# A change to a kernel

A Trainium2 kernel in raw Bass. Each change is traced through the code before it is run; then its result is given, and at the end why.

## The inputs

The reference program's inputs, by name, type and shape:

~~~text
x: float32 [8, 256, 256]
ctx_1024: float32 [8, 256, 256]
mask_1x1xSxS2_ik0: int32 [1, 1, 256, 256]
L0_attn_Wq: float32 [256, 256]
L0_attn_bq: float32 [256]
L0_attn_Wk: float32 [256, 256]
L0_attn_bk: float32 [256]
L0_attn_Wv: float32 [256, 256]
L0_attn_bv: float32 [256]
L0_attn_Wo: float32 [256, 256]
L0_attn_bo: float32 [256]
L0_xattn_Wv: float32 [256, 256]
L0_xattn_bv: float32 [256]
L0_xattn_Wk: float32 [256, 256]
L0_xattn_bk: float32 [256]
L0_xattn_Wq: float32 [256, 256]
L0_xattn_bq: float32 [256]
L0_xattn_Wo: float32 [256, 256]
L0_xattn_bo: float32 [256]
L0_ffn_Wg: float32 [256, 8]
L0_ffn_W1: float32 [8, 256, 1024]
L0_ffn_b1: float32 [8, 1024]
L0_ffn_W2: float32 [8, 1024, 256]
L0_ffn_b2: float32 [8, 256]
~~~

## The kernel

This version passes the check below. Parts that the changes do not touch are left out, as marked.

~~~python
from contextlib import ExitStack
from functools import partial
import concourse.bass as bass
from concourse import mybir
F32 = mybir.dt.float32
F32R = mybir.dt.float32r
BF16 = mybir.dt.bfloat16
I32 = mybir.dt.int32
U32 = mybir.dt.uint32
ALU = mybir.AluOpType
ACT = mybir.ActivationFunctionType
AX = mybir.AxisListType
P = 128
NB = 8
S = 256
D = 256
# ... lines 17 to 19 left out
NE = 8
FF = 1024
FT = FF // P
TT = NB * S // P
EPS = 1e-5
MASKED = -(2.0 ** 120)
WEIGHTS = [(m, n) for m in ("attn", "xattn") for n in ("Wq", "Wk", "Wv", "Wo")]
# ... lines 27 to 34 stand in the diff
TA = 10
FIRST = -((NE * (P - 1) - 2 * TA * P) // P)
LAST = MAX_TILES + 1 - FIRST
PARTS = (slice(0, TA), slice(TA, TT))
LOCAL = (TA, TT)
# ... lines 40 to 42 left out
class Step:
# ... lines 44 to 50 left out
    def inside(self, count):
        return not isinstance(self.v, int) or 0 <= self.v < count
LAST_BATCH = Step((NB - 1) // 2, (NB - 1) % 2)
def pipeline(eng, count, lag, body, first):
    for n in range(first):
        body(Step(n // 2, n % 2))
    pairs = (count - first) // 2
    with eng.Fori(first // 2, first // 2 + pairs) as j:
        for u in range(2):
            body(Step(j, u))
    for n in range(first + 2 * pairs, count + lag):
        body(Step(n // 2, n % 2))
def wait_count(eng, sem, count, apart):
    if apart is not None and not isinstance(count, int):
# ... lines 65 to 68 left out
    eng.wait_ge(sem, count)
class Event:
    def __init__(self, sem, per=1, unit=1):
        self.sem, self.per, self.unit = sem, per, unit
    def at(self, inst):
        inst.then_inc(self.sem, self.unit)
    def wait(self, eng, step, k=None, apart=None):
        if isinstance(step.v, int) and step.v < 0:
            return
        n = self.per if k is None else k + 1
        wait_count(eng, self.sem, step.j * (2 * self.per * self.unit) + (step.u * self.per + n) * self.unit, apart)
class ParityDma:
# ... lines 81 to 84 left out
    def wait(self, eng, step, apart=None):
        if isinstance(step.v, int) and step.v < 0:
            return
        wait_count(eng, self.sems[step.p], step.j * (16 * self.per) + 16 * self.per, apart)
class RowsIn:
    def __init__(self, sems):
        self.sems = sems
    def at(self, inst, step):
        early = isinstance(step.v, int) and 2 <= step.v < 4
        inst.then_inc(self.sems[step.v if early else step.p], 16)
    def wait(self, eng, step, apart=None):
        if isinstance(step.v, int) and step.v < 4:
            if step.v >= 0:
                eng.wait_ge(self.sems[step.v], 16)
            return
        wait_count(eng, self.sems[step.p], step.j * 16, apart)
def build(nc, inputs, out):
    with ExitStack() as ctx:
        run(Core(nc, inputs, out, ctx))
class Core:
    def __init__(self, nc, t, out, ctx):
        self.nc, self.t, self.out, self.ctx = nc, t, out, ctx
# ... lines 107 to 112 stand in the diff
def event(core, name, per=1):
    return Event(sem(core, name), per)
def dma_event(core, name, per=1):
    return ParityDma([sem(core, f"{name}{i}") for i in range(2)], per)
def run(core):
    nc, t = core.nc, core.t
    core.psum = [core.ctx.enter_context(nc.psum_tensor(f"bank{i}", [P, 512], F32)) for i in range(8)]
    top = nc.sbuf_usable_end
    core.base = (nc.sbuf_base + 63) // 64 * 64
    core.cursor = core.base
    core.top = top
# ... lines 124 to 133 left out
    for name, (engine, setup, finish) in programs.items():
        @engine
        def _(eng, name=name, setup=setup, finish=finish):
# ... lines 137 to 140 left out
            pipeline(eng, MAX_TILES, MOE_LAG, lambda it: experts(core, name, eng, it), first=UNROLLED)
            finish(core, eng)
def buffer(core, name, free, dt=F32, parts=P):
    size = {F32: 4, F32R: 4, BF16: 2, I32: 4, U32: 4}[dt]
# ... lines 145 to 147 left out
    handle = core.nc.alloc_sbuf_tensor_at(name, [parts, *free], dt, offset=core.cursor, align_bytes=32)
    core.cursor += (n * size + 31) // 32 * 32
    assert core.cursor <= core.top, (name, core.cursor, core.top)
    return handle
def plan_memory(core):
    top = core.top // 32 * 32
    places = top - NE * PLACE * 4
    def place(x):
        return places + x * PLACE * 4
    plan_shared(core)
    zone = core.cursor
    plan_late(core)
    late_end = core.cursor
    plan_early(core)
# ... lines 162 to 168 stand in the diff
    core.cursor = zone
    plan_late_experts(core, late_end)
    assert core.cursor <= places
    core.cursor = places
    core.experts_w = buffer(core, "experts_w", [NE * PLACE], F32R)
def plan_shared(core):
    sb = partial(buffer, core)
    core.ident = sb("ident", [P])
    core.ones = sb("ones", [P])
    core.x2_at = core.cursor
    core.x2 = sb("x2", [TT, D])
    core.logits = sb("logits", [TT, NE])
    core.gate_w = sb("gate_w", [KT, NE])
# ... lines 182 to 188 stand in the diff
    core.rstd = sb("rstd", [3, KT])
    core.minus_half = sb("minus_half", [KT])
    core.neg_ksq = sb("neg_ksq", [KT])
    core.r_den = sb("r_den", [KT])
    core.bias_col = {k: sb("bias_" + "_".join(k), [KT])
                     for k in (("attn", "bq"), ("attn", "bk"), ("attn", "bv"), ("xattn", "bq"), ("xattn", "bk"))}
def plan_late(core):
    sb = partial(buffer, core)
    core.w = {}
    core.tr_hi, core.tr_lo = [None] * 3, [None] * 3
    core.tr_hi[2], core.tr_lo[2] = sb("tr_hi2", [KT, S], F32R), sb("tr_lo2", [KT, S], F32R)
    core.w["xattn", "Wo"] = (sb("xattnWoh", [KT, D], F32R), sb("xattnWol", [KT, D], F32R))
    core.xn_ffn = sb("xn_ffn", [KT, D])
    core.xf_t = sb("xf_t", [KT, S])
def plan_early(core):
    sb = partial(buffer, core)
    core.neg_half = sb("neg_half", [P])
    for i in range(2):
        core.tr_hi[i], core.tr_lo[i] = sb(f"tr_hi{i}", [KT, S], F32R), sb(f"tr_lo{i}", [KT, S], F32R)
    for n in ("q", "p"):
        core.hi[n], core.lo[n] = sb(n + "_hi", [KT, S], F32R), sb(n + "_lo", [KT, S], F32R)
    core.hi["v"], core.lo["v"] = sb("v_hi", [KT, VCOLS], F32R), sb("v_lo", [KT, VCOLS], F32R)
# ... lines 211 to 213 left out
    core.bias_row = {k: sb("bias_" + "_".join(k), [D])
                     for k in (("attn", "bo"), ("xattn", "bv"), ("xattn", "bo"))}
def plan_even_stacks(core):
    sb = partial(buffer, core)
    core.q_stack, core.k_stack, core.v_aug = ([sb(f"{n}0", shape, dt), None] for n, shape, dt in (
        ("q_stack", [KT, H // KT, S], F32R), ("k_stack", [H // KT, S], F32R), ("v_aug", [KT, H, 32], F32)))
    core.hi["k"], core.lo["k"] = sb("k_hi", [KT, S], F32R), sb("k_lo", [KT, S], F32R)
def plan_odd_stacks(core):
    sb = partial(buffer, core)
    core.q_stack[1] = sb("q_stack1", [KT, H // KT, S], F32R)
    core.k_stack[1] = sb("k_stack1", [H // KT, S], F32R)
    core.v_aug[1] = sb("v_aug1", [KT, H, 32])
    core.exp_ring = sb("exp_ring", [8, 2, S])
    core.heads_t = sb("heads_t", [4, S])
    core.heads = sb("heads", [KT, D])
    core.value_bias = core.heads[:, 0, :].rearrange("p (m n) -> p m n", m=KT)
    core.ident_bf = sb("ident_bf", [P], BF16)
    core.mask_q = sb("mask_q", [KT, S], BF16)
    core.mask_k = sb("mask_k", [KT, S], BF16)
    core.max_hi = sb("max_hi", [S], F32R)
    core.max_lo = sb("max_lo", [S], F32R)
    core.one_rows = core.max_hi[0:1, :]
    core.row_max = sb("row_max", [KT, H])
    core.r_heads = sb("r_heads", [KT, H])
    for n in ("cq", "ck"):
        core.hi[n], core.lo[n] = sb(n + "_hi", [KT, S], F32R), sb(n + "_lo", [KT, S], F32R)
    core.ctx_in = sb("ctx_in", [KT, D])
    core.xn = sb("xn", [KT, D])
    core.xn_cross = sb("xn_cross", [KT, D])
    core.x1 = sb("x1", [KT, D])
    core.full = sb("full", [KT, S])
    core.mask_int = core.full[:, :, :].bitcast(I32)
    core.q_sq, core.k_sq = sb("q_sq", [KT, S]), sb("k_sq", [KT, S])
    core.prob = sb("prob", [KT, S])
def plan_late_experts(core, late_end):
    sb = partial(buffer, core)
    core.hid_hi = [sb(f"hid_hi{i}", [FT, P], F32R) for i in range(2)]
    core.y = [sb(f"y{i}", [D]) for i in range(2)]
    start = core.cursor
    row_hot, tile_vals = sb("row_hot", [count(1), P], F32R), sb("tile_vals", [count(1), 3, *col_shape(1)], F32R)
    end, core.cursor = core.cursor, start
    core.filler = sb("filler", [2, NE // 2, P])
    assert core.cursor <= end
    core.cursor = start + KT * S * 4
    assert core.cursor == late_end
    core.b1_rows = sb("b1_rows", [P])
    more = [sb(f"slots_in{i}", [D]) for i in range(2, 4)]
    more_now = [sb(f"gather_now{i}", [1], U32) for i in range(2, 4)]
    assert core.cursor <= end
    core.cursor = end
    core.b1_cols = sb("b1_cols", [NE * FT])
    core.b2_row = sb("b2_row", [NE * D])
    core.slots_in = [sb(f"slots_in{i}", [D]) for i in range(2)] + more
    core.slots_t = [sb(f"slots_t{i}", [KT, P]) for i in range(2)]
    core.b1_tile = [sb(f"b1_tile{i}", [FT]) for i in range(2)]
    core.gather_now = [sb(f"gather_now{i}", [1], U32) for i in range(2)] + more_now
    core.scatter_now = [sb(f"scatter_now{i}", [1], U32) for i in range(2)]
    core.iota_f = sb("iota_f", [P])
    core.iota_p = sb("iota_p", [TT], I32)
    core.token_f = sb("token_f", [TT])
    core.strict = sb("strict", [P])
    core.choice = sb("choice", [TT, 2])
    core.onehot = sb("onehot", [2, TT, NE])
    core.both = sb("both", [TT, NE])
    start = core.cursor
    core.totals = sb("totals", [TT, NE])
    core.within = sb("within", [TT, NE])
    core.running = [sb(f"running{i}", [TT, NE]) for i in range(2)]
    end, core.cursor = core.cursor, start
    core.cmp_tiles = sb("cmp_tiles", [LAST, NE - 1])
    core.jumps = sb("jumps", [LAST, NE - 1])
    assert core.cursor <= end
    core.cursor = start
    core.tmp = sb("tmp", [3, COLS[1] + 1])
    assert core.cursor <= end
    core.cursor = start
    core.iota_i = sb("iota_i", [P], I32)
    core.cursor = end
    core.rank = sb("rank", [TT, NE])
    core.picked = sb("picked", [2, TT, NE])
    core.slot = sb("slot", [2, TT])
    core.slot_int, core.tile_int, core.row_int = (sb(n, [2, TT], I32) for n in ("slot_int", "tile_int", "row_int"))
    core.slot_tile = sb("slot_tile", [2, TT])
    core.slot_row = sb("slot_row", [2, TT])
    core.first_count = sb("first_count", [NE])
    core.cmp_count = sb("cmp_count", [NE, 16])
    core.own_tiles = sb("own_tiles", [NE])
    core.tiles_of = [sb(f"tiles_of{i}", [NE]) for i in range(2)]
    core.taken_to = sb("taken_to", [NE])
    core.taken = sb("taken", [NE])
    core.jump = sb("jump", [NE])
    core.expert_f = sb("expert_f", [LAST])
    core.loads_f = sb("loads_f", [LAST])
    core.col_f = sb("col_f", [LAST])
    core.delta = sb("delta", [TT])
    core.ex = sb("ex", [TT])
    core.one_plus = sb("one_plus", [TT])
    core.weight = sb("weight", [2, TT])
    core.weight_hi, core.weight_lo = sb("weight_hi", [2, TT], F32R), sb("weight_lo", [2, TT])
    core.local_hot = [sb(f"local_hot{g}", [count(g), LOCAL[g]]) for g in range(2)]
    core.local_vals = [sb(f"local_vals{g}", [3, count(g), LOCAL[g]]) for g in range(2)]
    core.table = [sb("table0", [3, COLS[0]]), sb("table1", [3, COLS[1] + 1])]
    core.gather_idx = [sb(f"gather_idx{g}", [COLS[g] + g], U32) for g in range(2)]
    core.scatter_idx = [core.gather_idx[0], sb("scatter_idx1", [COLS[1] + 1], U32)]
    core.spare = sb("spare", [COLS[1] + 1])
    core.first_ids = sb("first_ids", [NE])
    core.total_count = sb("total_count", [NE])
    core.filler_row = sb("filler_row", [2, NE])
    core.slot_weight = [sb(f"slot_weight{g}", [COLS[g] + g]) for g in range(2)]
    start = core.cursor
    w1_odd = sb("w1_now1", [KT, FF])
    core.hid_lo = [sb(f"hid_lo{i}", [FT, P], F32R) for i in range(2)]
    end, core.cursor = core.cursor, core.x2_at
    core.w1_now = [sb("w1_now0", [KT, FF]), w1_odd]
    core.hid = sb("hid", [FT, P])
    assert core.cursor <= core.x2_at + EARLY_BATCHES * KT * D * 4
    core.cursor = start
    core.row_hot = ([sb(f"row_hot{i}", [count(0), P], F32R) for i in range(2)], [row_hot])
    core.tile_vals = ([sb(f"tile_vals{i}", [count(0), 3, *col_shape(0)], F32R) for i in range(2)], [tile_vals])
    assert core.cursor <= end
    core.cursor = end
# ... lines 335 to 338 left out
def make_events(core):
# ... lines 340 to 342 left out
    for n in "x_first0 x_first1 x_rest consts_first consts_in weights weights_value weights_cross weights_last mask_in experts_b residual_early residual_out".split():
        E[n] = sem(core, n)
    for n in ("const_pool const_vec weights_split masks_ready neg_mask prior_pool stacks_zero "
              "value_ones value_bias bias_product value_t value_t_copied value_product value_hi value_lo output_bias").split():
        E[n] = sem(core, n)
    core.ctx_loaded = dma("ctx_loaded")
    core.q_stacked, core.k_stacked = dma("q_stacked", 6), dma("k_stacked", 6)
    core.m["stacked"] = dma("m_stacked", 2)
    core.xn_stored = dma("xn_stored")
    per = dict(
# ... lines 353 to 356 left out
        p_ctxT=1, p_ck=1, p_cv=1, p_max=1, p_headsT=2, p_hT=1, p_y2=1, p_xfT=1, p_gate=1,
# ... lines 358 to 362 left out
        x2=1, xfT=1, gate=1, best=4,
    )
    for n, k in per.items():
# ... lines 366 to 373 stand in the diff
    per = dict(gnow=1, snow=1, xT=1, slots_t=1, hid=2, h=2, hid_hi=2, hid_lo=1, b1t=1,
               out=1, y=2)
    for n, k in per.items():
        core.m[n] = ev("m_" + n, k)
def loads(core, eng, dst, src, sem):
    eng.dma_start(dst, src).then_inc(sem, 16)
def x2_of(core, b):
    return core.x2[:, bass.ds(b.v * KT, KT), :]
def setup_sync(core, e):
    t, E = core.t, core.E
    x_rows = t["x"].rearrange("b (t p) d -> p (b t) d", p=P)
    loads(core, e, core.x2[:, 0:KT, :], x_rows[:, 0:KT, :], E["x_first0"])
    for i, (m, n) in enumerate(WEIGHTS):
        if i == 2:
            loads(core, e, core.x2[:, KT:2 * KT, :], x_rows[:, KT:2 * KT, :], E["x_first1"])
        loads(core, e, raw_weight(core, i), t[f"L0_{m}_{n}"].rearrange("(k p) n -> p k n", p=P),
                   E[("weights", "weights_value", "weights_cross", "weights_last")[i // 2]])
def setup_constants(core, e):
    t, sem = core.t, core.E["consts_in"]
    for key in (("attn", "bv"), ("xattn", "bk"), ("xattn", "bq")):
        bias_columns(core, e, key, sem)
    for (m, n), dst in core.bias_row.items():
        row = t[f"L0_{m}_{n}"].rearrange("(a n) -> a n", a=1)
        loads(core, e, dst[:, :], row.partition_broadcast(P), sem)
    loads(core, e, core.gate_w[:, :, :], t["L0_ffn_Wg"].rearrange("(k p) n -> p k n", p=P), sem)
def bias_columns(core, e, key, sem):
    (m, n), dst = key, core.bias_col[key]
    with core.nc.allow_non_contiguous_dma("256 bias values, one per partition"):
        for k in range(KT):
# ... lines 403 to 406 left out
            loads(core, e, dst[:, k:k + 1], col, sem)
def raw_weight(core, i):
    return core.exp_ring[:, i, :, :]
def weight_pieces(core):
    pieces = []
    for key in SPLIT_WEIGHTS:
        raw, (hi, lo) = raw_weight(core, WEIGHTS.index(key)), core.w[key]
        if key in (("xattn", "Wq"), ("xattn", "Wk")):
            for k in range(KT):
                pieces.append((raw[:, k, :].rearrange("p (i c d) -> p c d i", c=KT, d=HD),
                               *(w[:, k, :].rearrange("p (c d i) -> p c d i", c=KT, d=HD) for w in (hi, lo))))
        else:
            pieces.append((raw, hi[:, :, :], lo[:, :, :]))
    return pieces
def setup_scalar(core, e):
    t, E = core.t, core.E
    mask = t["mask_1x1xSxS2_ik0"].rearrange("a b q k -> (a b q) k")
    loads(core, e, core.mask_int, mask.rearrange("(t p) k -> p t k", p=P), E["mask_in"])
# ... lines 425 to 428 left out
def setup_gpsimd(core, e):
# ... lines 430 to 444 left out
    for part, value in ((core.hi["v"], 1.0), (core.lo["v"], 0.0)):
# ... lines 446 to 473 left out
def split_weights(core, name, e, first, count, loads_sem, loads_count):
# ... lines 475 to 477 left out
    for i in range(first, first + count):
        raw, hi, lo = pieces[i]
        if name == "scalar":
            e.activation(hi, raw, ACT.Copy).then_inc(E["weights_split"], 1)
        elif name == "vector":
            e.wait_ge(E["weights_split"], i + 1)
            e.tensor_tensor(lo, raw, hi.bitcast(F32), ALU.subtract).then_inc(E["const_vec"], 1)
# ... lines 485 to 491 left out
def combine_values(core, name, e, part):
# ... lines 493 to 495 left out
    hi, lo = core.w["attn", "Wvo"]
# ... lines 497 to 519 left out
    elif name == "scalar":
# ... lines 521 to 523 left out
        elif part == 1:
            e.wait_ge(E["value_product"], 1)
            e.activation(hi[:, :, :], core.psum[3][:, :], ACT.Copy).then_inc(E["value_hi"], 1)
    elif name == "vector":
        if part == 1:
            e.wait_ge(E["value_hi"], 1)
            e.tensor_tensor(lo[:, :, :], core.psum[3][:, :], hi[:, :, :].bitcast(F32), ALU.subtract)\
                .then_inc(E["value_lo"], 1)
            e.wait_ge(E["consts_in"], 16 * 10)
            for m in range(KT):
                e.tensor_scalar(core.value_bias[:, m, :], core.ones[:, :], core.bias_col["attn", "bv"][:, m:m + 1],
                                None, ALU.mult).then_inc(E["value_bias"], 1)
        elif part == 2:
            e.wait_ge(E["bias_product"], 1)
            row = core.bias_row["attn", "bo"]
            e.tensor_tensor(row[:, :], core.psum[4][:, 0:D], row[:, :], ALU.add).then_inc(E["output_bias"], 1)
# ... lines 540 to 567 left out
def attention(core, name, eng, it):
# ... lines 569 to 571 left out
            fn(core, name, eng, b, it, *args)
    def scores(lag, *tiles):
        for n in tiles:
            at(lag, st_scores, n)
# ... lines 576 to 585 stand in the diff
        at(-1, st_normalise, 0)
        if it.v == -1:
            setup_constants(core, eng)
            core.e["p_q"].wait(eng, it.back(-1))
            rows = core.t["x"].rearrange("b (t p) d -> p (b t) d", p=P)
            loads(core, eng, core.x2[:, 2 * KT:, :], rows[:, 2 * KT:, :], core.E["x_rest"])
# ... lines 592 to 599 left out
    choosing, placing = it.v == NB, it.v == NB + 1
    if it.v == -1:
        first_iteration(core, name, eng, it)
        return
    if it.v > 0:
        at(0, st_rbf)
# ... lines 606 to 611 stand in the diff
    if it.v > 0:
        at(0, st_rbf_split)
    at(3, st_moments, 2)
    if choosing and name == "gpsimd":
        routing_gpsimd(core, eng)
    if choosing and name == "vector":
        memory_over(core, eng)
        routing_choice(core, eng, 0)
    if placing and name == "vector":
# ... lines 621 to 628 stand in the diff
        prefix_product(core, eng, 0)
    if placing and name == "tensor":
        table_product(core, eng, 0, 0)
    at(2, st_weighted, 0)
# ... lines 633 to 640 stand in the diff
        table_product(core, eng, 0, 1)
    if it.v == 0 and name == "tensor":
# ... lines 643 to 655 stand in the diff
    if choosing and name == "vector":
        routing_counts(core, eng, 0)
        first_tiles(core, eng)
    if placing and name == "tensor":
        table_product(core, eng, 0, 3)
        b1_transpose(core, eng)
    if placing and name == "vector":
# ... lines 663 to 665 left out
    scores(1, 4, 5)
    at(0, st_project, "cq")
    at(-1, st_transpose, "xnT")
    scores(1, 6)
# ... lines 670 to 675 stand in the diff
    at(-1, st_key_norms)
    at(2, st_weighted, 3)
    scores(1, 12, 13)
    at(3, st_router_transpose)
    at(2, st_heads_transposed)
    scores(1, 14, 15)
    at(3, st_router)
# ... lines 683 to 690 stand in the diff
        routing_slots(core, eng, 0)
        routing_table(core, eng, 0, 0)
def bank_free(eng, b, *readers):
    for event, back, k in readers:
# ... lines 695 to 697 left out
def st_moments(core, name, eng, b, it, n):
    stats, eps_done, rstd_done, done = (core.e[f"ln{n}{x}"] for x in ("_stats", "_eps", "_rstd", ""))
    if name == "vector":
        src = core.x1[:, :, :] if n == 1 else x2_of(core, b)
        if n == 0:
            if isinstance(b.v, int) and b.v < 2:
# ... lines 704 to 715 left out
    elif name == "gpsimd":
        stats.wait(eng, b, apart=core.apart)
        eps_done.at(eng.tensor_scalar(core.rstd[:, n, :], core.moments[:, n, :, 1], EPS, None, ALU.add))
        eps_done.wait(eng, b)
        rstd_done.at(eng.tensor_tensor(core.rstd[:, n, :], core.rstd[:, n, :], core.minus_half[:, :], ALU.pow))
def st_normalise(core, name, eng, b, it, n):
    rstd_done, done = core.e[f"ln{n}_rstd"], core.e[f"ln{n}"]
    if name == "vector":
# ... lines 724 to 733 left out
        for t in range(KT):
            done.at(eng.tensor_scalar(dst[:, t, :], src[:, t, :], core.moments[:, n, t, 0:1],
                                      core.rstd[:, n, t:t + 1], ALU.subtract, ALU.mult))
    elif name == "gpsimd" and n == 0:
        bias = core.bias_row["attn", "bo"][:, :].rearrange("p (o n) -> p o n", o=1).to_broadcast([P, KT, D])
        done.wait(eng, b)
        if isinstance(b.v, int) and b.v == 0:
            eng.wait_ge(core.E["output_bias"], 1)
        core.e["xb"].at(eng.tensor_tensor(x2_of(core, b), x2_of(core, b), bias, ALU.add))
# ... lines 743 to 752 left out
def st_transpose(core, name, eng, b, it, which):
# ... lines 754 to 757 left out
    done, hi, lo = (core.e[x] for x in (f"p_{which}", f"{which}_hi", f"{which}_lo"))
# ... lines 759 to 788 left out
    elif name == "vector":
        hi.wait(eng, b)
# ... lines 791 to 808 left out
def st_project(core, name, eng, b, it, which):
# ... lines 810 to 813 left out
    hi, lo = core.hi[which], core.lo[which]
    done, rounded, split = (core.e[x] for x in (f"p_{which}", f"{which}_hi", f"{which}_split"))
# ... lines 816 to 865 left out
    elif name == "sync" and which in ("ck", "cq"):
        split.wait(eng, b, apart=core.apart)
# ... lines 868 to 1098 left out
def st_heads_transposed(core, name, eng, b, it):
    for qt in range(KT):
# ... lines 1101 to 1115 left out
        elif name == "vector":
# ... lines 1117 to 1120 left out
            if qt == 0:
                core.e["p_hT"].wait(eng, b.back(1))
            scale = core.r_heads[:, qt, :].rearrange("p (h o) -> p h o", o=1).to_broadcast([P, H, HD])
            core.e["headsN"].at(eng.tensor_tensor(core.heads[:, qt, :].rearrange("p (h d) -> p h d", h=H),
                                               view[:, :, 0:HD], scale, ALU.mult))
def st_output(core, name, eng, b, it):
# ... lines 1127 to 1138 left out
    elif name == "vector":
        core.e["p_y2"].wait(eng, b)
        core.e["resid1"].wait(eng, b)
        core.e["x2"].at(eng.tensor_tensor(x2_of(core, b), ps[:, :].rearrange("p (t n) -> p t n", t=KT),
                                       x2_of(core, b), ALU.add))
    elif name == "sync":
        store_residual(core, eng, b)
def store_residual(core, eng, b):
    core.e["x2"].wait(eng, b)
    loads(core, eng, core.out.rearrange("b (t p) d -> b p t d", p=P)[b.v], x2_of(core, b),
# ... lines 1149 to 1163 left out
def st_router(core, name, eng, b, it):
# ... lines 1165 to 1172 left out
    elif name == "vector":
        core.e["p_gate"].wait(eng, b)
        core.e["gate"].at(eng.tensor_copy(core.logits[:, bass.ds(b.v * KT, KT), :],
                                       ps[:, 0:KT * NE].rearrange("p (t n) -> p t n", t=KT)))
def memory_over(core, eng):
    core.e["p_cv"].wait(eng, LAST_BATCH)
    core.e["cv"].wait(eng, LAST_BATCH)
    core.e["resid1"].wait(eng, LAST_BATCH)
# ... lines 1181 to 1189 stand in the diff
    for x in range(NE):
        row = t["L0_ffn_b2"][NE - 1 - x:NE - x, :]
        loads(core, e, core.b2_row[:, x * D:(x + 1) * D], row.partition_broadcast(P), core.E["experts_b"])
def experts_rest_sync(core, e):
    e.wait_ge(core.r["order"], 1)
    e.wait_ge(core.E["residual_early"], 16 * EARLY_BATCHES)
# ... lines 1196 to 1226 stand in the diff
    e.iota(core.iota_i[:, :], pattern=[[1, P]], base=0, channel_multiplier=0).then_inc(pool, 1)
    e.wait_ge(pool, 1)
    e.tensor_copy(core.iota_f[:, :], core.iota_i[:, :]).then_inc(pool, 1)
# ... lines 1230 to 1262 left out
def b1_transpose(core, e):
    r, n = core.r, NE * FT
    e.wait_ge(r["b1_in"], 16 * NE)
    e.transpose(core.psum[0][:, 2 * P:2 * P + n], core.b1_rows[0:n, :], core.ident[0:n, 0:n]).then_inc(r["b1_t"], 1)
def link(core, inst):
    inst.then_inc(core.r["vec"], 1)
    core.linked += 1
def settle(core, e):
    e.wait_ge(core.r["vec"], core.linked)
# ... lines 1272 to 1282 left out
def routing_choice(core, e, g):
# ... lines 1284 to 1286 left out
    e.tensor_tensor(core.delta[:, part], core.top8[:, part, 1], core.top8[:, part, 0], ALU.subtract)\
        .then_inc(r["delta"], 1)
    link(core, e.tensor_copy(core.choice[:, part, :], core.idx8[:, part, 0:2]))
    settle(core, e)
# ... lines 1291 to 1295 left out
    settle(core, e)
    e.tensor_tensor(core.both[:, part, :], core.onehot[:, 0, part, :], core.onehot[:, 1, part, :], ALU.add)\
        .then_inc(r["both"], 1)
def running_sum(core, e, buffers, n):
    src, dst = buffers
    shift = 1
    while shift < n:
        link(core, e.tensor_copy(dst[:, 0:shift], src[:, 0:shift]))
        link(core, e.tensor_tensor(dst[:, shift:n], src[:, shift:n], src[:, 0:n - shift], ALU.add))
        settle(core, e)
# ... lines 1306 to 1308 left out
def routing_counts(core, e, g):
# ... lines 1310 to 1324 left out
    else:
        link(core, e.tensor_scalar(core.total_count[:, :], ends[:, n - 1, :], -1.0, None, ALU.add))
    link(core, e.tensor_tensor(core.rank[:, part, :], ends[:, 0:n, :], core.totals[:, 0:n, :], ALU.subtract))
    steps = core.iota_f[:, 1:TA + 1] if g == 0 else core.iota_f[:, 0:TT]
    link(core, e.scalar_tensor_tensor(out=core.cmp_count[:, :, 0:LOCAL[g]],
                                      in0=bc(ends[:, n - 1, :], [P, NE, LOCAL[g]], 2), scalar=1.0 / P,
                                      in1=bc(steps, [P, NE, LOCAL[g]], 1),
                                      op0=ALU.mult, op1=ALU.is_ge if g == 0 else ALU.is_gt))
    settle(core, e)
    link(core, e.tensor_tensor(core.rank[:, part, :], core.rank[:, part, :], core.within[:, 0:n, :], ALU.add))
    link(core, e.tensor_reduce(core.own_tiles[:, :], core.cmp_count[:, :, 0:LOCAL[g]], AX.X, ALU.add))
    settle(core, e)
def filler_rows(core, e):
    total, row = core.total_count, core.filler_row
    link(core, e.tensor_tensor(row[:, :, :], bc(total[:, :], [P, 2, NE], 1), bc(core.token_f[:, 0:2], [P, 2, NE], 2),
                               ALU.add))
    settle(core, e)
    link(core, e.tensor_tensor(row[:, :, :], row[:, :, :], core.rank[:, 0:2, :], ALU.subtract))
    settle(core, e)
    link(core, e.scalar_tensor_tensor(out=row[:, :, :], in0=core.both[:, 0:2, :], scalar=2.0 * NB * S,
                                      in1=row[:, :, :], op0=ALU.mult, op1=ALU.add))
    settle(core, e)
# ... lines 1347 to 1361 left out
def filler_columns(core, e):
# ... lines 1363 to 1365 left out
    settle(core, e)
def first_tiles(core, e):
    link(core, e.tensor_copy(core.tiles_of[0][:, :], core.own_tiles[:, :]))
    settle(core, e)
    ends = running_sum(core, e, [b[:, :] for b in core.tiles_of], NE)
    link(core, e.tensor_scalar(core.taken_to[:, :], ends, float(FIRST), None, ALU.min))
    settle(core, e)
    link(core, e.tensor_copy(core.taken[:, 0:1], core.taken_to[:, 0:1]))
    link(core, e.tensor_tensor(core.taken[:, 1:], core.taken_to[:, 1:], core.taken_to[:, 0:NE - 1], ALU.subtract))
    settle(core, e)
    link(core, e.tensor_scalar(core.jump[:, :], core.taken[:, :], -1.0, float(LOCAL[0]), ALU.mult, ALU.add))
    tile_numbers(core, e, core.taken_to, FIRST)
    link(core, e.tensor_tensor(core.col_f[:, 0:FIRST], core.col_f[:, 0:FIRST], core.iota_f[:, 0:FIRST], ALU.add))
    tile_tables(core, e, 0, FIRST)
def last_tiles(core, e):
    link(core, e.tensor_tensor(core.tiles_of[0][:, :], core.own_tiles[:, :], core.taken[:, :], ALU.subtract))
    link(core, e.tensor_tensor(core.jump[:, 0:NE - 1], core.taken[:, 1:], core.own_tiles[:, 0:NE - 1], ALU.subtract))
    settle(core, e)
    link(core, e.tensor_scalar(core.jump[:, 0:NE - 1], core.jump[:, 0:NE - 1], float(LOCAL[1]), None, ALU.add))
    ends = running_sum(core, e, [b[:, :] for b in core.tiles_of], NE)
    tile_numbers(core, e, ends, LAST)
    link(core, e.scalar_tensor_tensor(out=core.col_f[:, :], in0=core.col_f[:, :], scalar=core.taken[:, 0:1],
                                      in1=core.iota_f[:, 0:LAST], op0=ALU.add, op1=ALU.add))
    settle(core, e)
    link(core, e.tensor_scalar(core.col_f[:, :], core.col_f[:, :], float(COLS[1]), None, ALU.min))
    tile_tables(core, e, FIRST, LAST)
def tile_numbers(core, e, ends, n):
# ... lines 1393 to 1395 left out
    settle(core, e)
    link(core, e.tensor_reduce(core.expert_f[:, 0:n], cmp, AX.X, ALU.add))
    link(core, e.tensor_tensor(jumps, cmp, bc(core.jump[:, 0:NE - 1], [P, n, NE - 1], 1), ALU.mult))
    settle(core, e)
    link(core, e.tensor_reduce(core.col_f[:, 0:n], jumps, AX.X, ALU.add))
    link(core, e.tensor_scalar(core.expert_f[:, 0:n], core.expert_f[:, 0:n], -1.0, float(NE - 1), ALU.mult, ALU.add))
# ... lines 1402 to 1411 stand in the diff
    e.wait_ge(r["ex"], g + 1)
    link(core, e.tensor_scalar(core.one_plus[:, part], core.ex[:, part], 1.0, None, ALU.add))
    for j in range(2):
        link(core, e.tensor_tensor(core.picked[:, j, 0:n, :], core.rank[:, part, :], core.onehot[:, j, part, :],
                                   ALU.mult))
    settle(core, e)
    link(core, e.reciprocal(core.weight[:, 0, part], core.one_plus[:, part]))
    for j in range(2):
        link(core, e.tensor_reduce(core.slot[:, j, part], core.picked[:, j, 0:n, :], AX.X, ALU.add))
    settle(core, e)
    link(core, e.tensor_tensor(core.weight[:, 1, part], core.ex[:, part], core.weight[:, 0, part], ALU.mult))
    link(core, e.tensor_copy(core.slot_int[:, :, part], core.slot[:, :, part]))
    settle(core, e)
# ... lines 1425 to 1427 left out
    settle(core, e)
    link(core, e.tensor_copy(core.slot_tile[:, :, part], core.tile_int[:, :, part]))
    link(core, e.tensor_copy(core.slot_row[:, :, part], core.row_int[:, :, part]))
    link(core, e.tensor_tensor(core.weight_lo[:, :, part], core.weight[:, :, part],
                               core.weight_hi[:, :, part].bitcast(F32), ALU.subtract))
    settle(core, e)
    if g == 0:
        e.wait_ge(r["pool"], 7)
def routing_table(core, e, g, c):
    r, j, n, width = core.r, c // 2, count(g), LOCAL[g]
    first = PARTS[g].start + c % 2 * n
    tiles, buf = slice(first, first + n), c % 2 if g == 0 else 0
# ... lines 1440 to 1447 left out
    link(core, e.tensor_tensor(hot[:, :, :], bc(core.iota_f[:, 0:width], [P, n, width], 1),
                               bc(core.slot_tile[:, j, tiles], [P, n, width], 2), ALU.is_equal))
    e.tensor_tensor(row_hot[:, :, :], bc(core.iota_f[:, :], [P, n, P], 1),
                    bc(core.slot_row[:, j, tiles], [P, n, P], 2), ALU.is_equal)
    settle(core, e)
    for a, val in enumerate((core.token_f[:, tiles], core.weight_hi[:, j, tiles].bitcast(F32),
                             core.weight_lo[:, j, tiles])):
        link(core, e.tensor_tensor(vals[:, a, :, :], hot[:, :, :], bc(val, [P, n, width], 2), ALU.mult))
    settle(core, e)
    for a in range(3):
        last = e.tensor_tensor(tile_vals[:, :, a, :, :], bc(core.onehot[:, j, tiles, :], [P, n, NE, width], 3),
                               bc(vals[:, a, :, :], [P, n, NE, width], 2), ALU.mult)
    last.then_inc(r["slots"], 1)
def routing_index(core, e, g):
# ... lines 1462 to 1468 left out
    if g == 0:
        link(core, e.tensor_copy(core.b1_cols[:, :], core.psum[0][:, 2 * P:2 * P + NE * FT]))
        settle(core, e)
        e.tensor_tensor(core.slot_weight[g][:, :], core.table[g][:, 1, :], core.table[g][:, 2, :], ALU.add)\
            .then_inc(r["tabled"], 1)
    else:
        settle(core, e)
        for a in range(3):
            whole = core.table[1][:, a, 0:COLS[1]].rearrange("p (e t) -> p e t", e=NE)[:, :, 0:TA]
            link(core, e.tensor_tensor(whole, whole, core.table[0][:, a, :].rearrange("p (e t) -> p e t", e=NE),
                                       ALU.add))
        settle(core, e)
        link(core, e.tensor_tensor(core.slot_weight[g][:, :], core.table[g][:, 1, :], core.table[g][:, 2, :],
                                   ALU.add))
    link(core, e.tensor_scalar(core.gather_idx[g][:, :], ids, -1.0, 0.0, ALU.add, ALU.max))
    if g == 1:
        link(core, e.tensor_tensor(core.first_ids[:, :], core.first_ids[:, :],
                                   ids[:, 0:COLS[1]].rearrange("p (e t) -> p e t", e=NE)[:, :, 0], ALU.add))
        settle(core, e)
        link(core, e.tensor_copy(core.spare[:, 0:COLS[1]].rearrange("p (e t) -> p e t", e=NE),
                                 bc(core.first_ids[:, :], [P, NE, TT], 2)))
        settle(core, e)
        link(core, e.scalar_tensor_tensor(out=tmp[:, 2, 0:n], in0=ids, scalar=0.0, in1=core.spare[:, :],
                                          op0=ALU.is_equal, op1=ALU.mult))
        settle(core, e)
        link(core, e.scalar_tensor_tensor(out=core.scatter_idx[1][:, :], in0=ids, scalar=-1.0, in1=tmp[:, 2, 0:n],
                                          op0=ALU.add, op1=ALU.add))
    settle(core, e)
    e.tensor_copy(core.jump[:, :], core.taken[:, :]).then_inc(r["idx"], 1)
def experts(core, name, eng, it):
    n = it.v if isinstance(it.v, int) else None
    def at(lag, fn):
        b = it.back(lag)
        if b.inside(MAX_TILES):
            fn(core, name, eng, b)
    if name == "sync":
        if n == FIRST:
# ... lines 1506 to 1513 stand in the diff
            for b in (3, 4):
                core.xn_stored.wait(eng, Step(b // 2, b % 2))
        if n == FIRST:
# ... lines 1517 to 1524 left out
        elif n is None or n >= 6:
            at(0, ex_gather)
        if n == 1:
            st_moments(core, name, eng, LAST_BATCH, it, 2)
        at(4, ex_scatter)
    elif name == "tensor":
        if n == 1:
            st_output(core, name, eng, LAST_BATCH, it)
        at(1, ex_rows_t)
        at(2, ex_hidden)
        if n == 2:
            st_router_transpose(core, name, eng, LAST_BATCH, it)
# ... lines 1537 to 1539 left out
            filler_product(core, eng, n - 6)
        at(3, ex_out)
        if n in (8, 9, 10, 11):
            table_product(core, eng, 1, n - 8)
# ... lines 1544 to 1561 stand in the diff
            st_router_transpose(core, name, eng, LAST_BATCH, it)
        if n == 4:
            routing_exp(core, eng, 1)
    elif name == "vector":
        if n == 1:
# ... lines 1567 to 1582 stand in the diff
        if n == 3:
            st_router(core, name, eng, LAST_BATCH, it)
            st_best(core, name, eng, LAST_BATCH, it)
            routing_choice(core, eng, 1)
# ... lines 1587 to 1599 left out
def expert_of(core, eng, b):
    return eng.value_load(core.tile_expert[0:1, bass.ds(b.v, 1)], min_val=0, max_val=NE - 1)
def column_of(core, eng, b):
    g = 0 if isinstance(b.v, int) and b.v < FIRST else 1
    return g, eng.value_load(core.tile_col[0:1, bass.ds(b.v, 1)], min_val=0, max_val=COLS[g] + g - 1)
def gather_buffers(core, b):
    n = b.v if isinstance(b.v, int) and 2 <= b.v < 4 else b.p
    return core.slots_in[n], core.gather_now[n]
def ex_gather(core, name, eng, b):
    rows, now = gather_buffers(core, b)
    before = b.back(4 if isinstance(b.v, int) and b.v < 6 else 2)
    core.rows_in.wait(eng, before, apart=core.apart)
    g, col = column_of(core, eng, b)
    core.m["gnow"].at(eng.tensor_copy(now[:, :], core.gather_idx[g][:, bass.ds(col, 1)]))
    core.m["gnow"].wait(eng, b, apart=core.apart)
    core.m["xT"].wait(eng, before, apart=core.apart)
    core.rows_in.at(eng.indirect_dma_start(
        rows[:, :], None, core.xn_dram[0:PARTS[g].stop * P, :],
        bass.IndirectOffsetOnAxis(ap=now[:, :], axis=0)), b)
def ex_scatter(core, name, eng, b):
    core.rows_out.wait(eng, b.back(2), apart=core.apart)
    g, col = column_of(core, eng, b)
    core.m["snow"].at(eng.tensor_copy(core.scatter_now[b.p][:, :], core.scatter_idx[g][:, bass.ds(col, 1)]))
    core.m["snow"].wait(eng, b, apart=core.apart)
    core.m["y"].wait(eng, b, apart=core.apart)
    if isinstance(b.v, int) and b.v == 0:
# ... lines 1626 to 1628 left out
    core.rows_out.at(eng.indirect_dma_start(
        core.out_rows, bass.IndirectOffsetOnAxis(ap=core.scatter_now[b.p][:, :], axis=0),
        core.y[b.p][:, :], None, compute_op=ALU.add), b)
# ... lines 1632 to 1644 left out
def ex_load(core, name, eng, b):
# ... lines 1646 to 1648 left out
    core.w1_in.at(eng.dma_start(core.w1_now[b.p][:, :, :].rearrange("p (e k) n -> p e k n", e=1),
                                rows[:, bass.ds(x * -1 + (NE - 1), 1), :, :]), b)
def ex_hidden(core, name, eng, b):
    half_tiles = FT // 2
# ... lines 1653 to 1674 left out
    elif name == "vector":
        x = expert_of(core, eng, b)
        core.m["h"].wait(eng, b.back(2))
        core.m["b1t"].at(eng.tensor_copy(core.b1_tile[b.p][:, :], core.b1_cols[:, bass.ds(x * FT, FT)]))
# ... lines 1679 to 1683 left out
        core.m["hid_hi"].wait(eng, b)
        core.m["hid_lo"].at(eng.tensor_tensor(core.hid_lo[b.p][:, :, :], core.hid[:, :, :],
                                              core.hid_hi[b.p][:, :, :].bitcast(F32), ALU.subtract))
def ex_out(core, name, eng, b):
# ... lines 1688 to 1698 stand in the diff
            core.e["gate"].wait(eng, LAST_BATCH)
        for term, (left, part) in enumerate(((core.hid_hi, 0), (core.hid_hi, 1), (core.hid_lo, 0))):
            if term == 2:
                core.m["hid_lo"].wait(eng, b)
            for f in range(FT):
                mm = eng.matmul(ps[:, 0:D], left[b.p][:, f, :],
                                core.experts_w[:, bass.ds(x * PLACE + (part * FT * D + f * D), D)],
                                start=term == 0 and f == 0, stop=term == 2 and f == FT - 1)
        core.m["out"].at(mm)
    elif name == "vector":
# ... lines 1709 to 1711 left out
        if isinstance(b.v, int) and b.v == 0:
            eng.wait_ge(core.E["experts_b"], 16 * NE)
            core.xn_stored.wait(eng, LAST_BATCH)
        g, col = column_of(core, eng, b)
        core.m["y"].at(eng.tensor_tensor(core.y[b.p][:, :], ps[:, 0:D], core.b2_row[:, bass.ds(x * D, D)], ALU.add))
        core.m["y"].wait(eng, b, 0)
        core.m["y"].at(eng.tensor_scalar(core.y[b.p][:, :], core.y[b.p][:, :],
                                      core.slot_weight[g][:, bass.ds(col, 1)], None, ALU.mult))
# ... lines 1720 to 1725 left out
def finish_sync(core, e):
    for i in (MAX_TILES - 2, MAX_TILES - 1):
# ... lines 1728 to 1733 left out
def kernel(**inputs):
# ... lines 1735 to 1739 left out
    handles = {n: nc.dram_tensor(n, a.shape, mybir.dt.from_np(a.dtype), kind="ExternalInput").ap()
               for n, a in arrays.items()}
    out = nc.dram_tensor("out", (NB, S, D), F32, kind="ExternalOutput").ap()
# ... lines 1743 to 1745 left out
~~~

## The check

Each version is built for the chip and then run in the instruction-level simulator with its race detector on. The run must end, and the outputs must be finite and agree with the reference within bounds. A version can fail by a data race, a semaphore race, a deadlock, NaN or inf, wrong values, a read of memory that it has not written, or a refusal by the build. The simulator fills memory that was never written with NaN and refuses most reads of bytes that still belong to an earlier tile. The race detector takes semaphore waits and drains, with what follows from them, as order. Queue order serves between TensorE's matmuls and transposes, except in the row-tile case below; on another engine it does not order a compute instruction's write after an earlier compute instruction's read, whatever the distance. It also counts as data races, when nothing orders them, two engines on one PSUM bank and 32-partition quadrant, reads included; two matmuls from different row tiles of one tiling mode into one bank and quadrant; and two Pool instructions in which different Q7 cores both read or both write the same 16 partitions, the cores being counted from each operand's start partition. A wait on an engine's compute instruction covers its earlier compute instructions. Most reads of SBUF or PSUM bytes last written under another tensor's name are refused, padding included.

## Change 1, to the kernel above

~~~diff
--- before.py
+++ after.py
@@ -27,8 +27,8 @@
 SPLIT_WEIGHTS = [w for w in WEIGHTS if w not in (("attn", "Wv"), ("attn", "Wo"))]
 MOE_LAG = 4
 PLACE = 2 * FT * D
-EARLY = 1
-POOL_SPLITS = 3
+EARLY = 4
+PIECES = 4
 QROWS = 2 * 3 * HD
 VCOLS = D + 2
 MAX_TILES = (2 * NB * S + NE * (P - 1)) // P
@@ -107,6 +107,7 @@
         self.e, self.m, self.hi, self.lo = {}, {}, {}, {}
         self.linked = 0
         self.xn_dram = nc.dram_tensor("xn_rows", (NB * S, D), F32).ap()
+        self.w2_dram = nc.dram_tensor("w2_parts", (NE, P, PLACE), F32).ap()
         self.out_rows = out.rearrange("b s d -> (b s) d")
 def sem(core, name):
     return core.ctx.enter_context(core.nc.semaphore(name))
@@ -162,7 +163,7 @@
     assert core.cursor <= places
     core.cursor = place(NE - 3)
     plan_even_stacks(core)
-    assert core.cursor <= place(NE - EARLY)
+    assert core.cursor <= place(NE - 1)
     core.cursor = places
     plan_odd_stacks(core)
     assert core.cursor <= place(NE - 3)
@@ -182,7 +183,7 @@
     core.top8 = sb("top8", [TT, 8])
     core.idx8 = sb("idx8", [TT, 8], U32)
     core.tile_expert = sb("tile_expert", [MAX_TILES + 1], I32)
-    core.tile_splits = sb("tile_splits", [MAX_TILES + 1], I32)
+    core.tile_loads = sb("tile_loads", [MAX_TILES + 1], I32)
     core.tile_col = sb("tile_col", [MAX_TILES + 1], I32)
     core.stats = sb("stats", [3, KT, 6])
     core.moments = sb("moments", [3, KT, 2])
@@ -366,8 +367,7 @@
         core.e[n] = ev("e_" + n, k)
     core.r = {n: sem(core, "r_" + n) for n in
               "vec pool both filler filled prefix counted delta ex slots table tabled idx b1_in b1_t order".split()}
-    core.w2_in = [sem(core, f"w2_in{i}") for i in range(2)]
-    core.w2 = {n: sem(core, "w2_" + n) for n in "hi lo lo_pool".split()}
+    core.w2 = {n: sem(core, "w2_" + n) for n in "in hi lo out early late".split()}
     core.w1_in = dma_event(core, "w1_in")
     core.rows_in = RowsIn([sem(core, f"rows_in{i}") for i in range(4)])
     core.rows_out = dma_event(core, "rows_out")
@@ -576,10 +576,10 @@
     def exps(lag, *tiles):
         for n in tiles:
             at(lag, st_exps, n)
+    def split(piece):
+        if it.v < NE:
+            split_piece(core, name, eng, NE - 1 - it.v, piece)
     if name == "sync":
-        if it.v == 1:
-            for x in range(EARLY):
-                load_expert(core, eng, x)
         if it.v >= 0:
             at(0, st_project, "ck")
             at(0, st_project, "cq")
@@ -606,6 +606,8 @@
     elif name in ("tensor", "scalar"):
         setup_over(core, eng)
     at(-1, st_moments, 0)
+    if name == "scalar" and it.v < NE:
+        split_load(core, eng, NE - 1 - it.v)
     scores(1, 3)
     at(3, st_output)
     exps(2, 0, 1)
@@ -621,8 +623,6 @@
         routing_table(core, eng, 0, 1)
     at(0, st_transpose, "ctxT")
     exps(2, 2, 3, 4)
-    if placing and name in ("scalar", "gpsimd"):
-        split_expert(core, name, eng, 1)
     at(0, st_rbf_out)
     exps(2, 5, 6)
     if choosing and name == "tensor":
@@ -633,8 +633,7 @@
     exps(2, 7)
     at(0, st_moments, 1)
     exps(2, 8, 9)
-    if placing and name in ("scalar", "gpsimd"):
-        split_expert(core, name, eng, 2)
+    split(0)
     at(0, st_normalise, 1)
     exps(2, 10)
     if placing and name == "tensor":
@@ -643,13 +642,16 @@
         eng.wait_ge(core.E["const_vec"], len(weight_pieces(core)))
     at(0, st_project, "ck")
     exps(2, 11)
+    split(1)
     at(0, st_transpose, "xcT")
     at(2, st_weighted, 1)
     exps(2, 12)
+    split(2)
     if placing and name == "tensor":
         table_product(core, eng, 0, 2)
     at(-1, st_normalise, 0)
     exps(2, 13, 14, 15)
+    split(3)
     at(3, st_normalise, 2)
     if choosing and name == "scalar":
         routing_exp(core, eng, 0)
@@ -670,6 +672,8 @@
     at(2, st_weighted, 2)
     scores(1, 7, 8, 9)
     at(-1, st_project, "k")
+    if name == "scalar" and it.v < NE - 1:
+        split_store(core, eng, NE - 1 - it.v)
     scores(1, 10, 11)
     at(-1, st_project, "q")
     at(-1, st_value)
@@ -683,8 +687,9 @@
     at(0, st_cross_value)
     at(1, st_maxima)
     at(2, st_transpose, "hT")
-    if it.v == 2 and name in ("scalar", "gpsimd"):
-        split_expert(core, name, eng, 0)
+    if placing and name == "scalar":
+        for x in range(EARLY, NE):
+            load_expert(core, eng, x)
     scores(0, 0, 1, 2)
     at(3, st_best)
     if choosing and name == "vector":
@@ -1181,9 +1186,11 @@
 def experts_sync(core, e):
     t, r = core.t, core.r
     core.e["av"].wait(e, LAST_BATCH.back(1), 3)
-    for x in range(EARLY, POOL_SPLITS):
+    e.wait_ge(core.w2["out"], 16 * (NE - 1))
+    for x in range(1, EARLY - 1):
         load_expert(core, e, x)
     memory_over(core, e)
+    load_expert(core, e, EARLY - 1)
     for x in range(NE):
         rows = t["L0_ffn_b1"][NE - 1 - x].rearrange("(f p) -> f p", p=P)
         e.dma_start(core.b1_rows[x * FT:(x + 1) * FT, :], rows).then_inc(r["b1_in"], 16)
@@ -1196,31 +1203,34 @@
     ex_load(core, "sync", e, Step(0, 0))
     e.wait_ge(core.r["table"], 4)
     ex_load(core, "sync", e, Step(0, 1))
-    core.e["p_hT"].wait(e, LAST_BATCH)
-    for x in range(POOL_SPLITS, NE - 1):
-        load_expert(core, e, x)
 def load_expert(core, eng, x):
-    if x >= 2:
-        loaded(core, eng, x - 2)
-    loads(core, eng, expert_part(core, x, 1).bitcast(F32).rearrange("p (k n) -> p k n", k=FT),
-          core.t["L0_ffn_W2"][x].rearrange("(k p) n -> p k n", p=P), core.w2_in[x % 2])
-def loaded(core, eng, x):
-    eng.wait_ge(core.w2_in[x % 2], 16 * (x // 2 + 1))
-def expert_part(core, x, part):
-    start = (NE - 1 - x) * PLACE + part * FT * D
-    return core.experts_w[:, start:start + FT * D]
-def split_expert(core, name, eng, x):
-    hi, lo = expert_part(core, x, 0), expert_part(core, x, 1)
+    place = core.experts_w[:, (NE - 1 - x) * PLACE:(NE - x) * PLACE]
+    loads(core, eng, place.bitcast(F32), core.w2_dram[x], core.w2["early" if x < EARLY else "late"])
+def split_load(core, eng, x):
+    n = NE - 1 - x
+    if n > 0:
+        eng.wait_ge(core.w2["out"], 16 * n)
+    loads(core, eng, split_part(core, 1).bitcast(F32).rearrange("p (k n) -> p k n", k=FT),
+          core.t["L0_ffn_W2"][x].rearrange("(k p) n -> p k n", p=P), core.w2["in"])
+def split_part(core, part, piece=None):
+    start = (NE - 1) * PLACE + part * FT * D
+    if piece is None:
+        return core.experts_w[:, start:start + FT * D]
+    width = FT * D // PIECES
+    return core.experts_w[:, start + piece * width:start + (piece + 1) * width]
+def split_piece(core, name, eng, x, piece):
+    n = NE - 1 - x
+    hi, lo = split_part(core, 0, piece), split_part(core, 1, piece)
     if name == "scalar":
-        loaded(core, eng, x)
+        if piece == 0:
+            eng.wait_ge(core.w2["in"], 16 * (n + 1))
         eng.activation(hi, lo.bitcast(F32), ACT.Copy).then_inc(core.w2["hi"], 1)
-        return
-    eng.wait_ge(core.w2["hi"], x + 1)
-    rest = eng.tensor_tensor(lo, lo.bitcast(F32), hi.bitcast(F32), ALU.subtract)
-    if name == "gpsimd":
-        rest.then_inc(core.w2["lo_pool"], 1)
-    else:
-        rest.then_inc(core.w2["lo"], x + 1 if x == POOL_SPLITS else 1)
+    elif name == "vector":
+        eng.wait_ge(core.w2["hi"], PIECES * n + piece + 1)
+        eng.tensor_tensor(lo, lo.bitcast(F32), hi.bitcast(F32), ALU.subtract).then_inc(core.w2["lo"], 1)
+def split_store(core, eng, x):
+    eng.wait_ge(core.w2["lo"], PIECES * (NE - x))
+    loads(core, eng, core.w2_dram[x], core.experts_w[:, (NE - 1) * PLACE:].bitcast(F32), core.w2["out"])
 def routing_gpsimd(core, e):
     pool = core.r["pool"]
     memory_over(core, e)
@@ -1402,10 +1412,13 @@
     settle(core, e)
 def tile_tables(core, e, first, n):
     link(core, e.tensor_copy(core.tile_expert[:, first:first + n], core.expert_f[:, 0:n]))
-    link(core, e.tensor_scalar(core.loads_f[:, 0:n], core.expert_f[:, 0:n], -1.0, float(NE), ALU.mult, ALU.add))
-    settle(core, e)
+    link(core, e.tensor_scalar(core.loads_f[:, 0:n], core.expert_f[:, 0:n], float(NE - EARLY), 16.0 * (NE - EARLY),
+                               ALU.is_lt, ALU.mult))
+    settle(core, e)
+    link(core, e.tensor_scalar(core.loads_f[:, 0:n], core.loads_f[:, 0:n], 1.0, None, ALU.max))
     link(core, e.tensor_copy(core.tile_col[:, first:first + n], core.col_f[:, 0:n]))
-    e.tensor_copy(core.tile_splits[:, first:first + n], core.loads_f[:, 0:n]).then_inc(core.r["order"], 1)
+    settle(core, e)
+    e.tensor_copy(core.tile_loads[:, first:first + n], core.loads_f[:, 0:n]).then_inc(core.r["order"], 1)
 def routing_slots(core, e, g):
     r, part = core.r, PARTS[g]
     n = part.stop - part.start
@@ -1506,8 +1519,6 @@
             eng.wait_ge(core.r["order"], 2)
         if n is None or n >= 2:
             at(0, ex_load)
-        if n == 2:
-            load_expert(core, eng, NE - 1)
     elif name == "gpsimd":
         if n == 0:
             eng.wait_ge(core.r["idx"], 1)
@@ -1544,18 +1555,8 @@
         if n == 3:
             st_router(core, name, eng, LAST_BATCH, it)
     elif name == "scalar":
-        if n == 4:
-            split_expert(core, name, eng, 7)
         at(1, ex_rows_t)
-        if n == 1:
-            split_expert(core, name, eng, 3)
-        elif n == 3:
-            split_expert(core, name, eng, 5)
         at(2, ex_hidden)
-        if n == 2:
-            split_expert(core, name, eng, 4)
-        elif n == 3:
-            split_expert(core, name, eng, 6)
         if n == 2:
             store_residual(core, eng, LAST_BATCH)
             store_normalised(core, eng, LAST_BATCH)
@@ -1567,16 +1568,7 @@
             st_output(core, name, eng, LAST_BATCH, it)
             st_moments(core, name, eng, LAST_BATCH, it, 2)
             st_normalise(core, name, eng, LAST_BATCH, it, 2)
-        elif n == 2:
-            eng.wait_ge(core.w2["lo_pool"], POOL_SPLITS)
-            split_expert(core, name, eng, 3)
-        elif n == 3:
-            split_expert(core, name, eng, 4)
-            split_expert(core, name, eng, 5)
         at(2, ex_hidden)
-        if n == 3:
-            split_expert(core, name, eng, 6)
-            split_expert(core, name, eng, 7)
         if n == 12:
             routing_index(core, eng, 1)
         at(3, ex_out)
@@ -1688,11 +1680,14 @@
     ps = core.psum[1 + b.p]
     if name == "tensor":
         x = expert_of(core, eng, b)
-        if isinstance(b.v, int) and b.v < 3:
-            splits = eng.value_load(core.tile_splits[0:1, bass.ds(b.v, 1)], min_val=1, max_val=NE)
-            eng.wait_ge(core.w2["lo"], splits)
-        elif isinstance(b.v, int) and b.v == 3:
-            eng.wait_ge(core.w2["lo"], NE)
+        if isinstance(b.v, int) and b.v == 0:
+            eng.wait_ge(core.w2["lo"], PIECES * NE)
+            eng.wait_ge(core.w2["early"], 16 * (EARLY - 1))
+        if isinstance(b.v, int) and b.v < 6:
+            late = eng.value_load(core.tile_loads[0:1, bass.ds(b.v, 1)], min_val=1, max_val=16 * (NE - EARLY))
+            eng.wait_ge(core.w2["late"], late)
+        elif isinstance(b.v, int) and b.v == 6:
+            eng.wait_ge(core.w2["late"], 16 * (NE - EARLY))
         core.m["hid_hi"].wait(eng, b)
         core.m["y"].wait(eng, b.back(2), 0)
         if isinstance(b.v, int) and b.v == 1:
~~~

### Trace

1. Hunks in order.
- Constants: `EARLY` 1→4, `POOL_SPLITS` gone, `PIECES = 4`.
- New DRAM tensor `w2_dram`, shape (NE, P, PLACE).
- `plan_memory`: the assert names `place(NE - 1)`, equal to the old bound.
- `tile_splits` renamed `tile_loads`, same size.
- Semaphores: `w2_in[0..1]`, `lo_pool` removed; `w2` has in, hi, lo, out, early, late.
- `attention`: the sync load at `it.v == 1` goes; scalar `split_load`, `split(0..3)`, scalar `split_store` added; old `split_expert` calls go; placing scalar loads x = 4..7.
- `experts_sync`: waits on `out`, loads x = 1, 2, then 3 after `memory_over`.
- `experts_rest_sync`: loads and the `p_hT` wait removed.
- New `load_expert`, `split_load`, `split_part`, `split_piece`, `split_store`.
- `tile_tables`: new `loads_f` values.
- `experts`: all split calls removed.
- `ex_out`: waits on `lo`, `early`, `late`.

2. Sizes. PLACE = 2·8·256 = 4096 floats, 16 KiB per partition. A piece is 2048/4 = 512 columns. Expert x lives in place 7−x. Staging is place 7, columns 28672 to 32767. Even stacks end at or below `place(NE - 1)` by the assert, so staging overlaps no attention buffer. No SBUF grows, and the semaphore count rises by one.

3. Which trips run the split? `if it.v == -1: first_iteration(...); return` leaves before `split`. The sync branch has lines 592 to 599 left out; `split_piece` does nothing for sync anyway. Trips it.v = 0..7 give x = 7..0 and n = it.v.

4. Staging chain, scalar and vector.
- n = 0: load into the lo half, `in` → 16. Piece 0 waits `in >= 16`. Four activations, `hi` 1..4; vector waits `hi >= 1..4`, `lo` 1..4. The store waits `lo >= PIECES * (NE - x)` = 4, `out` → 16.
- n = 3: load waits `out >= 48`, piece 0 waits `in >= 64`, vector waits 13..16, store waits `lo >= 16`, `out` → 64.
- n = 7: load waits `out >= 112`, `in >= 128`, `hi` 29..32, `lo` ends at 32; no store, since `it.v < NE - 1` fails. Expert 0 remains in place 7, its own place.
Does the next load overwrite bytes still being read? `out >= 16 * n` follows store n−1, which followed `lo >= 4n`, which followed every `hi`. The new activations write hi after `in`, thus after that store read it. Each of `in` and `out` has one DMA in flight at a time, so every wait value has a single meaning. Pieces are disjoint columns; vector touches piece p only after scalar's read of it.

5. Can the added waits close a cycle? Both engines meet `split(k)` at the same textual position, scalar producing and vector consuming. The store's wait needs vector's `split(3)`, earlier in the same trip. `out >= 16n` needs a store from the previous trip. All new edges point backward in the text.

6. Operands. The scalar Copy into an F32R view and the vector subtract into F32R are the forms of the old `split_expert`, now 512 wide, all in SBUF from partition 0. Both new DMAs use `.bitcast(F32)` against an F32 DRAM tensor, so no cast is asked of a HWDGE queue. Rows are 16 KiB contiguous, 128 partitions. `w2_dram[x]` for x = 7..1 is written by `split_store` before any load; x = 0 is never loaded.

7. Early loads. Sync waits `out >= 112`, reached at it.v = 6, then loads x = 1, 2 into places 6 and 5 behind the unchanged `av` wait, which released those same places before. x = 3 goes to place 4, inside the odd-stack zone (places 0 to 4), behind `memory_over` as well: `p_cv`, `cv`, `resid1` of batch 7. The old code loaded it behind `core.e["p_hT"].wait(e, LAST_BATCH)`. What lies in place 4? With H = 8, KT = 2 (lines 17 to 19 left out; H taken from the score tiles 0..15): q_stack1 8192, k_stack1 4096, v_aug1 2048, exp_ring 16384, heads_t 4096, heads 2048, total 36864; ident_bf 256, masks 2048, max_hi/lo 2048, row_max and r_heads 128, total 41344. Then 2048 each: cq/ck 49536, ctx_in 51584, xn 53632, xn_cross 55680, x1 57728, full 59776, q_sq and k_sq 63872, prob 65920. Place 4 starts at 65536, so only the last 384 bytes of `prob` lie there. `prob` sits with the self-attention buffers; its readers are left out. No printed line reads `prob` after `resid1` of batch 7.

8. Late loads. At it.v = 9 scalar loads x = 4..7 into places 3..0 right after `at(2, st_transpose, "hT")`, batch 9−2 = 7. `load_expert` itself has no wait. These places hold the odd stacks, exp_ring, heads_t, heads, x1. Is the DMA ordered after their last readers? The scalar part of `st_transpose` is left out; the printed vector part waits `hi`, so scalar produces `hT_hi`, a PSUM read that must follow `done`, `p_hT` of batch 7. That is the event the removed sync line waited on. `p_hT` follows `headsN`, which follows the head transposes and the weighted products, covering exp_ring, v_aug1, heads_t and heads. The hT outputs `tr_hi[2]`, `tr_lo[2]` are in `plan_late`, outside the places. `st_output` reads x2, not x1. The loads read `w2_dram[4..7]`, stored at it.v = 3..0, and scalar already passed `out >= 112` at it.v = 7.

9. `early`. Three DMAs, final 48; `16 * (EARLY - 1)` = 48 is the full count, so overlapping flights are harmless. `lo >= 32` is the final count too, covering expert 0.

10. `late`. `expert_f` holds the place p = 7 − cmp sum. Places below 4 are the late experts: `is_lt 4` times 64 gives 64, else 0, and `max 1.0` turns 0 into 1. Each step is separated by `settle`, and the last copy increments `order` after the linked `tile_col` copy has settled. A tile with p < 4 waits 64, the full count. A tile with p ≥ 4 waits `late >= 1`. FIRST = −((1016 − 2560)//128) = 13, so tiles 0..5 come from `first_tiles`. Tiles are ordered from expert 0 upward; about 2560 assignments over 8 experts give some two full tiles each, so tile 0 has p = 7 and the wait value is 1.

11. Is `late >= 1` a sound wait? Four DMAs increment `late` by 16 each, issued back to back with no wait between them. The Trainium skill, DMA: Bandwidth & Descriptors, states that a semaphore for DMA is waited on in multiples of 16, that engines post their shares independently, and that intermediate values of a semaphore shared by DMAs in flight can be filled by any of them. Value 1 can be met by any of the four unordered loads. No data depends on it, because tile 0 reads place 7, covered by `lo >= 32`. Still, it is a wait that different increments can meet, and no printed line orders tensor after all four completions before it: the old `splits` value counted in-order increments of the vector engine, whereas these come from unordered DMAs. The wait for 64 first comes at a late tile or at `b.v == 6`. If scalar's loads happened to be complete in the run, nothing in the semaphore order records that.

12. Removed waits. `lo_pool` on vector and the `loaded` chain guarded only the deleted splits. Sync's `p_hT` wait also preceded later `ex_load` calls, whose target `w1_now` lies over x2 and the late-expert zone, guarded by `residual_early` and `table >= 4`.

13. Weighing. The staging chain closes on full counts, and the late loads rest on scalar's `p_hT` dependence. The `prob` tail under place 4 is a possible data race resting on unprinted readers. The wait `late >= 1` at tile 0 stands on every schedule against four unordered DMA increments. The expected first failure is a semaphore race on `w2_late`; a pass needs the detector to accept a partial count that guards no data.

Verdict before the run: it fails with a semaphore race (chance of passing: 36 in 100).

### Result

The version failed with a semaphore race.

~~~text
SemaphoreRace: PE (I-6243) waits for semaphore $235 w2_late >= 1, which can be met by Activation (I-2902) (incremented it to 16) and also by Activation (I-2905) (incremented it to 64): on hardware the wait may pass after either.
~~~

## Trying a fix

Step 11 found it: the PE wait `w2_late >= 1` can be met by Activation's first load (16) or fourth (64). One repair is a floor reached before the late loads: one semaphore, 48 from the early loads, awaited by scalar before it issues the others, full at 112.

~~~diff
--- before.py
+++ after.py
@@ -368,5 +368,5 @@
     core.r = {n: sem(core, "r_" + n) for n in
               "vec pool both filler filled prefix counted delta ex slots table tabled idx b1_in b1_t order".split()}
-    core.w2 = {n: sem(core, "w2_" + n) for n in "in hi lo out early late".split()}
+    core.w2 = {n: sem(core, "w2_" + n) for n in "in hi lo out early".split()}
     core.w1_in = dma_event(core, "w1_in")
     core.rows_in = RowsIn([sem(core, f"rows_in{i}") for i in range(4)])
@@ -689,4 +689,5 @@
     at(2, st_transpose, "hT")
     if placing and name == "scalar":
+        eng.wait_ge(core.w2["early"], 16 * (EARLY - 1))
         for x in range(EARLY, NE):
             load_expert(core, eng, x)
@@ -1206,5 +1207,5 @@
 def load_expert(core, eng, x):
     place = core.experts_w[:, (NE - 1 - x) * PLACE:(NE - x) * PLACE]
-    loads(core, eng, place.bitcast(F32), core.w2_dram[x], core.w2["early" if x < EARLY else "late"])
+    loads(core, eng, place.bitcast(F32), core.w2_dram[x], core.w2["early"])
 def split_load(core, eng, x):
     n = NE - 1 - x
@@ -1416,5 +1417,5 @@
                                ALU.is_lt, ALU.mult))
     settle(core, e)
-    link(core, e.tensor_scalar(core.loads_f[:, 0:n], core.loads_f[:, 0:n], 1.0, None, ALU.max))
+    link(core, e.tensor_scalar(core.loads_f[:, 0:n], core.loads_f[:, 0:n], 16.0 * (EARLY - 1), None, ALU.add))
     link(core, e.tensor_copy(core.tile_col[:, first:first + n], core.col_f[:, 0:n]))
     settle(core, e)
@@ -1685,8 +1686,8 @@
             eng.wait_ge(core.w2["early"], 16 * (EARLY - 1))
         if isinstance(b.v, int) and b.v < 6:
-            late = eng.value_load(core.tile_loads[0:1, bass.ds(b.v, 1)], min_val=1, max_val=16 * (NE - EARLY))
-            eng.wait_ge(core.w2["late"], late)
+            late = eng.value_load(core.tile_loads[0:1, bass.ds(b.v, 1)], min_val=16 * (EARLY - 1), max_val=16 * (NE - 1))
+            eng.wait_ge(core.w2["early"], late)
         elif isinstance(b.v, int) and b.v == 6:
-            eng.wait_ge(core.w2["late"], 16 * (NE - EARLY))
+            eng.wait_ge(core.w2["early"], 16 * (NE - 1))
         core.m["hid_hi"].wait(eng, b)
         core.m["y"].wait(eng, b.back(2), 0)
~~~

Early tiles wait for 48, which only the three early loads supply, since scalar issues the four late ones after that count; late tiles wait for the full 112. The new scalar wait closes no cycle: sync issues load 3 before the b1 rows, and tensor's `b1_transpose` needs those before transposing `hT`. A hidden race over place 4, the tail of `prob`, or over places 0 to 3 remains the main risk. Chance of passing: 82 in 100.

The patched version passed the check.

The pass confirms that 48 and 112 on the shared semaphore are each met by one set of loads, and that the new wait closes no cycle; the patched version was not run on a chip. It cures the fault that the message names. The tail of `prob` is not all that lies in place 4, as the hindsight shows. The patch gives up the overlap of ScalarE's four loads with the three early ones. Keeping `late`, waiting for its first load before issuing the others and taking 16 as the floor would be another place.

## Why change 1 failed

The rule comes from the message: one wait value must not be meetable by more than one set of increments that nothing orders. The Trainium skill, DMA: Bandwidth & Descriptors, agrees that only a full count means the data landed. Before the change, `tile_splits` was compared with `w2["lo"]`, which one engine, VectorE, raised in its own order.

On a chip the wait for 1 guards no data. Such a tile reads places 4 to 7, already covered by `lo >= 32` and `early >= 48`, so only the checker objects (chip not run).

The trace in hindsight. Step 11 decided it, with steps 10 and 13 supplying the value and the ranking.

The result settles the closing doubt: the detector refuses a count that more than one set of unordered increments can meet, even where the wait guards no data. The patched version keeps the load of x = 3 behind the `av` wait, `out >= 112` and `memory_over`, without the old `p_hT` wait, and that load into place 4 raised no race in the simulator.

Step 7 is false on H and on the contents of place 4. The heads are D = H·HD columns wide, so H = 8 would make HD 32 and `QROWS` = 6·HD = 192, more than the 128 partitions. One head's 256 by 256 scores fill one `exp_ring` slot of 512 columns, so the sixteen score tiles are sixteen heads, and H is 16. Counted again with H = 16, `prob` ends at byte 80384, and place 4, from byte 65536 on, holds the end of `ctx_in` and all of `xn`, `xn_cross`, `x1`, `full`, `q_sq`, `k_sq` and `prob`. So step 8 is false where it puts `x1` in places 0 to 3, and the try is false where it names only the tail of `prob`. The last readers of several of these buffers are in left-out lines, so for them the absence of a race rests on the run. Step 8 also rested on the left-out scalar part of `st_transpose`. Step 10 estimated the expert of tile 0 from the counts.

To carry over. When a wait value on a DMA semaphore is computed at run time, list every value it can take, the floor for "nothing needed" included. Each above 0 that no earlier wait already covers must be the full count of one set of DMAs, and every other increment of that semaphore must be ordered after the wait or after the increments that it counts. Where groups share a semaphore, a wait between them gives that order.
